# A change to a kernel

A Trainium2 kernel in raw Bass. Each change is traced through the code before it is run; then its result is given, and at the end why.

## The inputs

From the reference program:

~~~python
kernel_name = 'mk_adj_resnorm_d1_adj_r2_3b2b76'
_drawn_inputs = setup_inputs
def setup_inputs(seed: int=0):
    np.random.seed(seed)
    _w = jnp.asarray
    def _rec_inputs():
        import jax
        import jax.numpy as jnp
        _gk = jax.random.key(seed)
        x = -0.0002422 + 1 * jax.random.normal(jax.random.fold_in(_gk, 1), (128, 64, 512), jnp.float32)
        _a = jax.random.bernoulli(jax.random.fold_in(_gk, 2), 0.125, (128, 64, 64))
        _a = jnp.logical_or(_a, jnp.swapaxes(_a, -1, -2))
        _a = jnp.logical_or(_a, jnp.eye(64, dtype=bool))
        adj = _a.astype(jnp.int32)
        return (x, adj)
    x, adj = _rec_inputs()
    def _L0_gnn_setup():
        import jax, jax.numpy as jnp
        import numpy as np
        IN_DIM = 512
        OUT_DIM = 512
        BATCH = 128
        NUM_OBJS = 100
        key = jax.random.key(seed)
        k1, k2, k3, k4, k5 = jax.random.split(key, 5)
        stdv = 1.0 / np.sqrt(OUT_DIM)
        feature = jax.random.normal(k1, (BATCH, NUM_OBJS, IN_DIM), dtype=jnp.float32)
        graph = jax.random.randint(k2, (BATCH, NUM_OBJS, NUM_OBJS), 0, 2, dtype=jnp.int32)
        weight = jax.random.uniform(k3, (IN_DIM, OUT_DIM), dtype=jnp.float32, minval=-stdv, maxval=stdv)
        wq = jax.random.uniform(k4, (IN_DIM, OUT_DIM), dtype=jnp.float32, minval=-stdv, maxval=stdv)
        wk = jax.random.uniform(k5, (IN_DIM, OUT_DIM), dtype=jnp.float32, minval=-stdv, maxval=stdv)
        return {'feature': feature, 'graph': graph, 'weight': weight, 'wq': wq, 'wk': wk}
    _L0_gnn_all = _L0_gnn_setup()
    _L0_gnn_in = {k: v for k, v in _L0_gnn_all.items() if k in ('weight', 'wq', 'wk')}
    del _L0_gnn_all
    return {'x': x, 'adj': adj, 'L0_gnn_weight': _L0_gnn_in['weight'], 'L0_gnn_wq': _L0_gnn_in['wq'], 'L0_gnn_wk': _L0_gnn_in['wk']}
def setup_inputs(seed=0):
    import zlib
    import numpy as np
    out = dict(_drawn_inputs(seed))
    spreads = {}
    factors = {}
    for name, (base, spread) in spreads.items():
        noise = np.random.default_rng([zlib.crc32(name.encode()), seed]).standard_normal(out[name].shape)
        drawn = base * np.exp(spread * noise) if base else spread * noise
        out[name] = jnp.asarray(drawn.astype(out[name].dtype))
    for name, factor in factors.items():
        out[name] = (out[name] * factor).astype(out[name].dtype)
    return out
~~~

## The kernel

This version passes the check below. Parts that the changes do not touch are left out, as marked.

~~~python
from contextlib import ExitStack
import concourse.bass as bass
from concourse import mybir
ALU = mybir.AluOpType
ACT = mybir.ActivationFunctionType
AX_X = mybir.AxisListType.X
F32 = mybir.dt.float32
F32R = mybir.dt.float32r
I32 = mybir.dt.int32
P = 128
Q = 32
EPS = 1e-5
HIGH, LOW = 0, 1
def gnn_layer(nc: bass.Bass, x, adj, weight, wq, wk, out):
    B, N, D = x.shape
    C = D // P
    R = 4
    TB = P // N
    GB = R * TB
    ROWS = R * P
    G = B // GB
    H = C // 2
    W = D // 2
# ... lines 24 to 31 left out
    with ExitStack() as ctx:
        def sb(name, shape, dt=F32):
            return ctx.enter_context(nc.sbuf_tensor(name, shape, dt))
        def sem(name):
            return ctx.enter_context(nc.semaphore(name))
# ... lines 37 to 42 left out
        parts = sb("parts", [P, 6, D])
# ... lines 44 to 74 left out
        product = [ctx.enter_context(nc.psum_tensor(f"product{i}", [P, D], F32)) for i in range(4)]
        raw_logits = ctx.enter_context(nc.psum_tensor("raw_logits", [P, R, 2, P], F32))
        attended = [ctx.enter_context(nc.psum_tensor(f"attended{i}", [P, D], F32)) for i in range(2)]
# ... lines 78 to 96 left out
        z_done, z_kept, z_added = sem("z_done"), sem("z_kept"), sem("z_added")
        z_high, z_low, z_low_pool = sem("z_high"), sem("z_low"), sem("z_low_pool")
        t_added, t_high, t_low = sem("t_added"), sem("t_high"), sem("t_low")
        m_kept = sem("m_kept")
        m_added, m_sums_high, m_sums_low = sem("m_added"), sem("m_sums_high"), sem("m_sums_low")
        v_ready, v_high, v_low = sem("v_ready"), sem("v_high"), sem("v_low")
        logits_ready = sem("logits_ready")
        folded = sem("folded")
        compared, mask_ready, masked = sem("compared"), sem("mask_ready"), sem("masked")
        max_ready, shifted = sem("max_ready"), sem("shifted")
        exp_ready, total_ready, inverse_ready = sem("exp_ready"), sem("total_ready"), sem("inverse_ready")
        probs_ready = sem("probs_ready")
        blocks_high, blocks_low = sem("blocks_high"), sem("blocks_low")
        out_ready = sem("out_ready")
        residual_added = sem("residual_added")
        stats_ready, moments_ready = sem("stats_ready"), sem("moments_ready")
        var_ready, rstd_ready, mean_ready = sem("var_ready"), sem("rstd_ready"), sem("mean_ready")
        shift_ready = sem("shift_ready")
        normalised, normalised_end = sem("normalised"), sem("normalised_end")
        def halves_before(g):
            return 2 * g - 2
        FIRST_TILES = (1, 2, 3, 0)
        Z_ORDER = (1, 2, 6, 5, 7, 4, 3)
        T_ORDER = (1, 2, 0, 3)
        A11, A21, A12, A22 = range(4)
        LEFT = {1: A11, 2: A12, 4: A22, 5: 4, 6: 5, 7: 6, 3: 7}
        RIGHT_SUM = {5: 0, 6: 1, 7: 2, 4: 3}
        Z_BANK = {1: 0, 6: 0, 7: 0, 4: 0, 2: 1, 5: 2, 3: 2}
        V_BANK = (1, 0, 2, 3)
        FIRST_V_BANK = (0, 1, 2, 3)
        def z_place(k, g):
            return 7 * (g - 1) + Z_ORDER.index(k) + 1
        def z_block(s, J, n):
            return zT[:, J * H:(J + 1) * H, s, n * W:(n + 1) * W]
        def two_rows(flat):
            return flat.rearrange("p (j n) -> p j n", n=W)
        FIRST_UNITS = ((1, 0), (1, 1), (2, 0), (2, 1), (3, 0), (3, 1), (1, 2), (2, 2), (3, 2), (1, 3), (2, 3), (3, 3))
        TURN_WQ_AFTER = (3, 2)
        END_BANKS = (attended[0], attended[1], product[0], product[1], attended[0])
        END = R - 1
        END_V_BANKS = (product[3], product[2])
        HALF_ROWS = (slice(0, D // 2), slice(D // 2, D))
        m_banks = [raw_logits[:, 0:2].rearrange("p r s n -> p (r s n)"),
                   raw_logits[:, 2:4].rearrange("p r s n -> p (r s n)"), attended[0][:], attended[1][:]]
        def load_tiles(queue, quadrants, first, last, loaded):
            blocks_of = slice(first * C, (last + 1) * C)
            for q in quadrants:
                queue.dma_start(x_quads[q * Q:(q + 1) * Q, blocks_of], x_cols[0, q, :, blocks_of]).then_inc(loaded, 16)
        def load_w(queue, quadrants, h):
            for q in quadrants:
                queue.dma_start(w_raw[q * Q:(q + 1) * Q, h * H:(h + 1) * H],
                                w_rows[q, :, h * H:(h + 1) * H]).then_inc(w_loaded[h], 16)
        def load_front(queue, quadrants):
            load_tiles(queue, quadrants, 1, 1, x_tile1_loaded)
            load_w(queue, quadrants, 0)
        def turned_wq(j):
            return m_banks[j].rearrange("p (b k a) -> p b k a", b=C, a=Q)
        def wq_columns(j, s):
            return wqT[:, :, s].rearrange("p b (k q a) -> p b k q a", k=C, q=C)[:, :, :, j]
        def steps(engine, step):
            step(0, 0, 0, first=True)
            step(1, 0, 1, second=True)
            with engine.Fori(0, (G - 4) // 2) as i:
                step(2 * i + 2, i + 1, 0)
                step(2 * i + 3, i + 1, 1)
            step(G - 2, (G - 2) // 2, 0)
            step(G - 1, (G - 1) // 2, 1, last=True)
        block = ctx.enter_context(nc.Block())
        @block.sync
        def _(sp):
            def load_quads(dst, src, loaded):
                for q in range(C):
                    sp.dma_start(dst[q * Q:(q + 1) * Q], src[q]).then_inc(loaded, 16)
            def load_turned(g):
                if g == 0:
                    sp.wait_ge(tile_turned, R)
                else:
                    sp.wait_ge(turned, halves_before(g) + 2)
                load_quads(x_quads[:], x_cols[g + 1], x_quads_loaded)
            def load_rows(g):
                slot = g % 2
                sp.wait_ge(stored[slot], 16 * (g // 2 + 1))
                sp.dma_start(x_sb[:, slot], x_rows[g]).then_inc(x_loaded[slot], 16)
            def store(g):
                sp.wait_ge(normalised, R * (g + 1))
                sp.dma_start(out_rows[g], x_sb[:, g % 2]).then_inc(stored[g % 2], 16)
            for slot in range(2):
# ... lines 184 to 212 left out
            for r in range(R):
                if r < END:
                    sp.wait_ge(normalised, R * (G - 1) + r + 1)
                else:
                    sp.wait_ge(normalised_end, 1)
                sp.dma_start(out_rows[G - 1, :, r], x_sb[:, 1, r]).then_inc(stored[1], 16)
# ... lines 219 to 221 left out
        def _(pe):
            def split_product(bank, stationary, moving, chunks=range(C), starts=True, last=C - 1, goes_on=False):
                for c in chunks:
                    for s, t in ((HIGH, HIGH), (HIGH, LOW), (LOW, HIGH)):
                        mm = nc.tensor.matmul(bank, stationary(c, s), moving(c, t),
                                              start=(starts and c == 0 and s == t), stop=(c == last and s == LOW),
                                              skip_group_check=goes_on)
                return mm
            def right(k, slot, kk, t):
                if k in RIGHT_SUM:
                    return t_split[:, RIGHT_SUM[k], kk, t, :]
                c = kk if k == 1 else H + kk
                n = 1 if k == 3 else 0
                return xT[:, slot, c, t, n * W:(n + 1) * W]
            def z_product(g, slot, k):
                if k in RIGHT_SUM:
                    pe.wait_ge(t_low, 4 * (g - 1) + T_ORDER.index(RIGHT_SUM[k]) + 1)
                for j in range(H):
                    mm = split_product(product[Z_BANK[k]][:, j * W:(j + 1) * W],
                                       lambda c, s: m_split[:, LEFT[k], c, s, j * P:(j + 1) * P],
                                       lambda c, s: right(k, slot, c, s), chunks=range(H), starts=k in (1, 2, 5) and j == 0,
                                       last=H - 1, goes_on=True)
                mm.then_inc(z_done, 1)
            def v_tile(slot, r, banks=V_BANK):
                split_product(product[banks[r]][:], lambda c, s: xT[:, slot, c, s, r * P:(r + 1) * P],
                              lambda c, s: w_split[:, c, s, :]).then_inc(v_ready, 1)
            def logits_of(g, slot, first=False):
                for r in range(R):
                    if first and r == 0:
                        pe.wait_ge(first_z_low, C)
                        pe.wait_ge(m_kept, H)
                    elif not first and r % H == 0:
                        pe.wait_ge(z_low, 2 * (g - 1) + r // H + 1)
                        pe.wait_ge(z_low_pool, 2 * (g - 1) + r // H + 1)
                    rows = slice(r * P, (r + 1) * P)
                    for c in range(C):
                        nc.tensor.matmul(raw_logits[:, r], zT[:, c, HIGH, rows], xT[:, slot, c, :, rows],
                                         start=(c == 0), stop=False)
                        mm = nc.tensor.matmul(raw_logits[:, r, HIGH], zT[:, c, LOW, rows],
                                              xT[:, slot, c, HIGH, rows], start=False, stop=(c == C - 1))
                mm.then_inc(logits_ready, 1)
            def v_end_half(h):
                split_product(END_V_BANKS[h][:, HALF_ROWS[h]], lambda c, s: xT[:, 1, c, s, END * P:(END + 1) * P],
                              lambda c, s: w_split[:, c, s, HALF_ROWS[h]]).then_inc(v_ready, 1)
# ... lines 266 to 288 left out
            def turn_wq(j):
                pe.wait_ge(wq_loaded[j // H], 16)
                for b in range(C):
                    mm = nc.tensor.transpose(m_banks[j][:, b * P:(b + 1) * P],
                                             wq_raw[:, j].rearrange("p (o b) -> p b o", b=C)[:, b], identity[:])
                mm.then_inc(wq_turned, 1)
            def idle_products(n):
                for _ in range(n):
                    nc.tensor.matmul(product[1][:], blocks[:, HIGH, 0, :],
                                     blocks[:, HIGH].rearrange("p r n -> p (r n)"), start=True, stop=True)
            pe.wait_ge(blocks_cleared, 1)
            idle_products(16)
            for r, c in FIRST_UNITS:
                if c == 0:
                    pe.wait_ge(tile_low, r)
                if c < H:
                    pe.wait_ge(w_low, c + 1)
                else:
                    pe.wait_ge(w_low_pool, c - H + 1)
                mm = split_product(product[FIRST_V_BANK[r]][:], lambda c, s: xT[:, 0, c, s, r * P:(r + 1) * P],
# ... lines 309 to 319 left out
                              lambda c, s: wqT[:, c, s, :]).then_inc(m_ready, 1)
            pe.wait_ge(tile_low, R)
            def first_left(c, i, s):
                block = (A11, A21, A12, A22)[2 * (c // H) + i // H]
                return m_split[:, block, c % H, s, (i % H) * P:(i % H + 1) * P]
            def first_step():
                for i in range(C):
                    if i > 0:
                        pe.wait_ge(v_low, i)
                    for c in range(C):
                        if i == 0:
                            pe.wait_ge(m_low, c + 1)
                        mm = split_product(product[i][:], lambda c, s: first_left(c, i, s),
                                           lambda c, s: xT[:, 0, c, s, :], chunks=[c])
                    mm.then_inc(first_z_ready, 1)
                pe.wait_ge(first_z_low, 1)
                v_tile(0, 0, FIRST_V_BANK)
                logits_of(0, 0, first=True)
            def step(g, half, slot, first=False, second=False, last=False):
                if first:
                    first_step()
                    return
                pe.wait_ge(turned_low, halves_before(g) + 2)
                pe.wait_ge(v_low, R if second else R * g - R + 2)
                z_product(g, slot, 1)
                z_product(g, slot, 2)
                if second:
                    pe.wait_ge(m_sums_low, H)
                pe.wait_ge(z_kept, 3 * (g - 1) + 1)
                z_product(g, slot, 6)
                pe.wait_ge(v_low, R * g - R + 3)
                z_product(g, slot, 5)
                pe.wait_ge(z_kept, 3 * (g - 1) + 2)
                z_product(g, slot, 7)
                for r in (0, 1):
                    attend(g - 1, r)
                pe.wait_ge(z_kept, 3 * (g - 1) + 3)
                z_product(g, slot, 4)
                for r in (2, 3):
                    attend(g - 1, r)
                pe.wait_ge(z_added, 3 * (g - 1) + 2)
                z_product(g, slot, 3)
                if last:
                    end_of(g, slot)
                    return
                pe.wait_ge(z_added, 3 * (g - 1) + 1)
                v_tile(slot, 0)
                logits_of(g, slot)
                v_tile(slot, 1)
                v_tile(slot, 2)
                v_tile(slot, 3)
            def end_of(g, slot):
# ... lines 372 to 385 left out
                for h in range(2):
                    attend_end(END, R + h, HALF_ROWS[h])
            steps(pe, step)
        @block.scalar
        def _(act):
            def turn_high(u, s, h, dst):
                act.wait_ge(turned, u + 1)
                nc.scalar.copy(dst[:, h * H:(h + 1) * H, HIGH, :], halfT[:, s]).then_inc(turned_high, 1)
            def tile_part(r, n):
                act.wait_ge(tile_turned, n + 1)
                nc.scalar.copy(xT[:, 0, :, HIGH, r * P:(r + 1) * P], tileT[:, r]).then_inc(tile_high, 1)
            def wq_part(j):
                act.wait_ge(wq_turned, j + 1)
                nc.scalar.copy(wq_columns(j, HIGH), turned_wq(j)).then_inc(wq_high, 1)
            def wk_part(j):
                act.wait_ge(wk_turned, j + 1)
                nc.scalar.copy(wkT[:, :, HIGH, j * P:(j + 1) * P], wk_turned_chunk[j]).then_inc(wk_high, 1)
            def w_part(c):
                act.wait_ge(w_loaded[c // H], 16 * C)
                nc.scalar.copy(w_split[:, c, HIGH, :], w_raw[:, c, :]).then_inc(w_high, 1)
            def m_part(j):
                act.wait_ge(m_ready, j + 1)
                nc.scalar.copy(m_split[:, 2 * (j // H):2 * (j // H) + 2, j % H, HIGH, :],
                               two_rows(m_banks[j])).then_inc(m_high, 1)
            def keep_m(k):
                act.wait_ge(m_ready, k + 1)
                act.wait_ge(wk_low, k + 1)
                nc.scalar.copy(parts[:, k], m_banks[k]).then_inc(m_kept, 1)
            def m_sums_part(k):
                act.wait_ge(m_added, 4 * k + 4)
                nc.scalar.copy(m_split[:, 4:8, k, HIGH, :], m_sums[k]).then_inc(m_sums_high, 1)
            def keep(g, i, k):
                act.wait_ge(z_done, z_place(k, g))
                nc.scalar.copy(parts[:, i], product[0][:]).then_inc(z_kept, 1)
            def added_part(g, i, J, n):
                act.wait_ge(z_added, 3 * (g - 1) + i + 1)
                nc.scalar.copy(z_block(HIGH, J, n), two_rows(parts[:, 3 + i])).then_inc(z_high, 1)
            def z21_part(g):
                act.wait_ge(z_done, z_place(4, g))
                nc.scalar.copy(z_block(HIGH, 1, 0), two_rows(product[0][:])).then_inc(z_high, 1)
            def first_z_part(i):
                act.wait_ge(first_z_ready, i + 1)
                nc.scalar.copy(zT[:, i, HIGH, :], product[i][:]).then_inc(first_z_high, 1)
            def t_part(g, i):
                act.wait_ge(t_added, 4 * (g - 1) + i + 1)
                nc.scalar.copy(t_split[:, i, :, HIGH, :], t_raw[:, i]).then_inc(t_high, 1)
            def v_part(g, r, n=None):
                act.wait_ge(v_ready, R * g + (r if n is None else n) + 1)
                bank = (V_BANK if n is None else FIRST_V_BANK)[r]
                nc.scalar.copy(v[:, r, HIGH, :], product[bank][:]).then_inc(v_high, 1)
            def v_end_part(h):
                act.wait_ge(v_ready, R * G + h)
                nc.scalar.copy(v[:, END, HIGH, HALF_ROWS[h]], END_V_BANKS[h][:, HALF_ROWS[h]]).then_inc(v_high, 1)
            def normalise_tile(slot, r):
                nc.scalar.activation(x_sb[:, slot, r, :], x_sb[:, slot, r, :], ACT.Identity, bias=shift[:, r:r + 1],
                                     scale=rstd[:, r:r + 1]).then_inc(normalised, 1)
            def normalise(g, slot):
                act.wait_ge(shift_ready, g + 1)
                for r in range(R):
                    normalise_tile(slot, r)
            load_front(act, (2, 3))
            tile_part(1, 0)
            w_part(0)
# ... lines 449 to 451 left out
            w_part(2)
            w_part(3)
            wq_part(0)
            wk_part(0)
            for j in range(1, C):
                wq_part(j)
            v_part(0, FIRST_TILES[0], 0)
            wk_part(1)
            v_part(0, FIRST_TILES[1], 1)
            v_part(0, FIRST_TILES[2], 2)
            wk_part(2)
            wk_part(3)
            tile_part(0, 3)
            for j in range(H):
                m_part(j)
                keep_m(j)
            for j in range(H, C):
                m_part(j)
            def step(g, half, slot, first=False, second=False, last=False):
                def turn_part(h):
                    turn_high(halves_before(g + 1) + h, h, h, xT[:, 1 - slot])
                def t_parts(tiles):
                    for i in tiles:
                        t_part(g + 1, i)
                if first:
                    m_sums_part(0)
                    first_z_part(0)
                    m_sums_part(1)
                    first_z_part(1)
                    first_z_part(2)
                    turn_part(0)
                    turn_part(1)
                    first_z_part(3)
                    v_part(g, FIRST_TILES[3], 3)
                    t_parts(T_ORDER[0:1])
                    keep(g + 1, 0, 1)
                    t_parts(T_ORDER[1:3])
                else:
                    act.wait_ge(logits_ready, g)
                    act.wait_ge(v_ready, R * g)
                    if second:
                        keep(g, 2, 7)
                        added_part(g, 0, 0, 0)
                        turn_part(0)
                    else:
                        if not last:
                            turn_part(0)
                        keep(g, 0, 1)
                        if not last:
                            turn_part(1)
                        added_part(g, 0, 0, 0)
                        keep(g, 1, 6)
                        keep(g, 2, 7)
                    added_part(g, 1, 1, 1)
                    z21_part(g)
                    if not last and not second:
                        t_parts(T_ORDER[0:2])
                    added_part(g, 2, 0, 1)
                    if not last and not second:
                        t_parts(T_ORDER[2:4])
                    if second:
                        turn_part(1)
                    act.wait_ge(out_ready, R * g)
                    v_part(g, 0)
                    normalise(g - 1, 1 - slot)
                    if not last:
                        v_part(g, 1)
                act.wait_ge(shifted, g + 1)
                nc.scalar.activation(logits[:], logits[:], ACT.Exp).then_inc(exp_ready, 1)
                if first:
                    keep(g + 1, 1, 6)
                    act.wait_ge(blocks_cleared, 1)
                act.wait_ge(probs_ready, g + 1)
                for t in range(TB):
                    nc.scalar.copy(blocks[t * N:(t + 1) * N, HIGH, :, t * N:(t + 1) * N],
                                   probs[t * N:(t + 1) * N]).then_inc(blocks_high, 1)
                if first:
                    t_parts(T_ORDER[3:4])
                if second:
                    v_part(g, 2)
                    t_parts(T_ORDER)
                    v_part(g, 3)
                if last:
                    v_part(g, 1)
                    v_part(g, 2)
                    v_end_part(0)
                    v_end_part(1)
                elif not first and not second:
                    v_part(g, 2)
                    v_part(g, 3)
            steps(act, step)
            for r in range(END):
                act.wait_ge(shift_ready, G + r)
                normalise_tile(1, r)
        @block.vector
        def _(dve):
            def turn(u, h, src, first=False):
                if not first:
                    dve.wait_ge(turned_low, u - 1)
                nc.vector.transpose(halfT[:, h].rearrange("p b (k a) -> p b k a", a=Q),
                                    src.rearrange("p k (b c) -> p b k c", c=Q)[:, h * H:(h + 1) * H]).then_inc(turned, 1)
            def turn_tile(r, loaded):
                dve.wait_ge(loaded, 16 * C)
                nc.vector.transpose(tileT[:, r].rearrange("p b (k a) -> p b k a", a=Q),
                                    x_quads[:, C * r:C * r + C].rearrange("p k (b c) -> p b k c", c=Q)
                                    ).then_inc(tile_turned, 1)
            def tile_part(r, n):
                dve.wait_ge(tile_high, n + 1)
                rows = slice(r * P, (r + 1) * P)
                nc.vector.tensor_tensor(xT[:, 0, :, LOW, rows], tileT[:, r], xT[:, 0, :, HIGH, rows].bitcast(F32),
                                        ALU.subtract).then_inc(tile_low, 1)
            def wq_part(j):
                dve.wait_ge(wq_high, j + 1)
                nc.vector.tensor_tensor(wq_columns(j, LOW), turned_wq(j), wq_columns(j, HIGH).bitcast(F32),
                                        ALU.subtract).then_inc(wq_low, 1)
            def turn_wk(j):
                dve.wait_ge(wk_loaded[j], 16 * C)
                nc.vector.transpose(wk_turned_chunk[j].rearrange("p b (k a) -> p b k a", a=Q),
                                    wk_quads[:, C * j:C * j + C].rearrange("p k (c b) -> p b k c", c=Q)
                                    ).then_inc(wk_turned, 1)
            def wk_part(j):
                dve.wait_ge(wk_high, j + 1)
                cols = slice(j * P, (j + 1) * P)
                nc.vector.tensor_tensor(wkT[:, :, LOW, cols], wk_turned_chunk[j],
                                        wkT[:, :, HIGH, cols].bitcast(F32), ALU.subtract).then_inc(wk_low, 1)
            def low_part(split, whole):
                return nc.vector.tensor_tensor(split[:, LOW, :], whole, split[:, HIGH, :].bitcast(F32), ALU.subtract)
            def m_part(j):
                dve.wait_ge(m_high, j + 1)
                if j < H:
                    dve.wait_ge(m_kept, j + 1)
                place = slice(2 * (j // H), 2 * (j // H) + 2)
                nc.vector.tensor_tensor(m_split[:, place, j % H, LOW, :], two_rows(m_banks[j]),
                                        m_split[:, place, j % H, HIGH, :].bitcast(F32), ALU.subtract).then_inc(m_low, 1)
            def add_m(k):
                near, far, sums = parts[:, k], m_banks[H + k], m_sums[k]
                dve.wait_ge(m_kept, k + 1)
                dve.wait_ge(m_ready, H + k + 1)
                dve.wait_ge(wk_low, C)
                nc.vector.tensor_tensor(sums[:, 0], near[:, W:D], far[:, W:D], ALU.add).then_inc(m_added, 1)
                nc.vector.tensor_tensor(sums[:, 2], near[:, 0:W], near[:, W:D], ALU.subtract).then_inc(m_added, 1)
                dve.wait_ge(m_added, 4 * k + 1)
                nc.vector.tensor_tensor(sums[:, 1], sums[:, 0], near[:, 0:W], ALU.subtract).then_inc(m_added, 1)
                dve.wait_ge(m_added, 4 * k + 3)
                nc.vector.tensor_tensor(sums[:, 3], far[:, 0:W], sums[:, 1], ALU.subtract).then_inc(m_added, 1)
            def m_sums_part(k):
                dve.wait_ge(m_sums_high, k + 1)
                nc.vector.tensor_tensor(m_split[:, 4:8, k, LOW, :], m_sums[k], m_split[:, 4:8, k, HIGH, :].bitcast(F32),
                                        ALU.subtract).then_inc(m_sums_low, 1)
            def add_up(g, i, k, kept):
                dve.wait_ge(z_done, z_place(k, g))
                dve.wait_ge(z_kept, 3 * (g - 1) + kept + 1)
                nc.vector.tensor_tensor(parts[:, 3 + i], product[Z_BANK[k]][:], parts[:, kept],
                                        ALU.add).then_inc(z_added, 1)
            def z21_part(g):
                dve.wait_ge(z_high, C * (g - 1) + 3)
                nc.vector.tensor_tensor(z_block(LOW, 1, 0), two_rows(product[0][:]), z_block(HIGH, 1, 0).bitcast(F32),
                                        ALU.subtract).then_inc(z_low, 1)
            def z12_part(g):
                dve.wait_ge(z_high, C * (g - 1) + 4)
                nc.vector.tensor_tensor(z_block(LOW, 0, 1), two_rows(parts[:, 5]), z_block(HIGH, 0, 1).bitcast(F32),
                                        ALU.subtract).then_inc(z_low, 1)
            def first_z_part(i):
                dve.wait_ge(first_z_high, i + 1)
                low_part(zT[:, i], product[i][:]).then_inc(first_z_low, 1)
            def w_part(c):
                dve.wait_ge(w_high, c + 1)
                low_part(w_split[:, c], w_raw[:, c, :]).then_inc(w_low, 1)
            def v_part(g, r, n=None):
                dve.wait_ge(v_high, R * g + (r if n is None else n) + 1)
                low_part(v[:, r], product[(V_BANK if n is None else FIRST_V_BANK)[r]][:]).then_inc(v_low, 1)
            def add_residual(g, slot, r):
                dve.wait_ge(out_ready, R * g + r + 1)
                nc.vector.tensor_tensor(x_sb[:, slot, r, :], attended[r % 2][:], x_sb[:, slot, r, :],
                                        ALU.add).then_inc(residual_added, 1)
            def take_stats(g, slot, r):
                dve.wait_ge(residual_added, R * g + r + 1)
                nc.vector.bn_stats(stats[:, r, :], x_sb[:, slot, r, :]).then_inc(stats_ready, 1)
            def v_end_part(h):
                dve.wait_ge(v_high, R * G + h)
                nc.vector.tensor_tensor(v[:, END, LOW, HALF_ROWS[h]], END_V_BANKS[h][:, HALF_ROWS[h]],
                                        v[:, END, HIGH, HALF_ROWS[h]].bitcast(F32), ALU.subtract).then_inc(v_low, 1)
            def add_residual_end(r, n, cols=slice(0, D)):
                dve.wait_ge(out_ready, R * (G - 1) + n)
                nc.vector.tensor_tensor(x_sb[:, 1, r, cols], END_BANKS[n - 1][:, cols], x_sb[:, 1, r, cols],
                                        ALU.add).then_inc(residual_added, 1)
            def aggregate_end(r):
                dve.wait_ge(stats_ready, R * (G - 1) + r + 1)
                aggregate([r])
            def aggregate(tiles):
                for r in tiles:
                    nc.vector.bn_aggr(moments[:, r, :], stats[:, r, :]).then_inc(moments_ready, 1)
            def make_mask(g):
                nc.vector.tensor_scalar(linked[:], adj_sb[:, bass.ts(g, R)], 0.0, None,
                                        ALU.not_equal).then_inc(compared, 1)
                dve.wait_ge(compared, g + 1)
                nc.vector.transpose(mask[:].rearrange("m r n -> m (r n)"),
                                    linked[:].rearrange("m r n -> m (r n)")).then_inc(mask_ready, 1)
            def fold_and_mask(g):
                dve.wait_ge(logits_ready, g + 1)
                for t in range(TB):
                    nc.vector.tensor_reduce(logits[t * N:(t + 1) * N],
                                            raw_logits[t * N:(t + 1) * N].rearrange("p r s n -> p r n s")
                                            [:, :, t * N:(t + 1) * N], AX_X, ALU.add).then_inc(folded, 1)
                dve.wait_ge(folded, 2 * g + 2)
                dve.wait_ge(mask_ready, g + 1)
                nc.vector.scalar_tensor_tensor(out=logits[:], in0=logits[:], scalar=0.0, in1=mask[:],
                                               op0=ALU.max, op1=ALU.mult).then_inc(masked, 1)
            def subtract_max(g):
                dve.wait_ge(masked, g + 1)
                nc.vector.tensor_reduce(neg_max[:], logits[:], AX_X, ALU.max, negate=True).then_inc(max_ready, 1)
                dve.wait_ge(max_ready, g + 1)
                nc.vector.tensor_tensor(logits[:], logits[:], neg_max[:].unsqueeze(2).broadcast_to([P, R, N]),
                                        ALU.add).then_inc(shifted, 1)
            def softmax(g, first):
                dve.wait_ge(exp_ready, g + 1)
                nc.vector.tensor_reduce(total[:], logits[:], AX_X, ALU.add).then_inc(total_ready, 1)
                dve.wait_ge(total_ready, g + 1)
                nc.vector.reciprocal(inverse[:], total[:]).then_inc(inverse_ready, 1)
                if not first:
                    dve.wait_ge(blocks_high, 2 * g)
                dve.wait_ge(inverse_ready, g + 1)
                nc.vector.tensor_tensor(probs[:], logits[:], inverse[:].unsqueeze(2).broadcast_to([P, R, N]),
                                        ALU.mult).then_inc(probs_ready, 1)
            def blocks_part(g):
                dve.wait_ge(probs_ready, g + 1)
                for t in range(TB):
                    dve.wait_ge(blocks_high, 2 * g + t + 1)
                    place = slice(t * N, (t + 1) * N)
                    nc.vector.tensor_tensor(blocks[place, LOW, :, place], probs[place],
                                            blocks[place, HIGH, :, place].bitcast(F32),
                                            ALU.subtract).then_inc(blocks_low, 1)
# ... lines 684 to 697 left out
            turn_wk(1)
            v_part(0, FIRST_TILES[0], 0)
            wk_part(1)
            turn_wk(2)
            v_part(0, FIRST_TILES[1], 1)
            wk_part(2)
            turn_wk(3)
            v_part(0, FIRST_TILES[2], 2)
            wk_part(3)
            tile_part(0, 3)
            for j in range(C):
                m_part(j)
            def turn_half(g, h, first=False):
                dve.wait_ge(x_quads_loaded, 16 * C * (g + 1))
                if first:
                    dve.wait_ge(tile_low, R)
                else:
                    dve.wait_ge(t_added, 4 * g)
                turn(halves_before(g + 1) + h, h, x_quads[:], first)
            def rest(g):
                fold_and_mask(g)
                subtract_max(g)
                v_part(g, 1)
                softmax(g, False)
                blocks_part(g)
                v_part(g, 2)
                make_mask(g + 1)
                v_part(g, 3)
            def first_step():
                for k in range(H):
                    add_m(k)
                for k in range(H):
                    m_sums_part(k)
                turn_half(0, 0, True)
                first_z_part(0)
                turn_half(0, 1, True)
                for i in range(1, C):
                    first_z_part(i)
                dve.wait_ge(adj_loaded, 16 * 8)
                make_mask(0)
                v_part(0, FIRST_TILES[3], 3)
                fold_and_mask(0)
                subtract_max(0)
                softmax(0, True)
                blocks_part(0)
            def second_step():
                add_up(1, 0, 2, 0)
                dve.wait_ge(x_loaded[0], 16)
                for r in (0, 1):
                    add_residual(0, 0, r)
                add_up(1, 1, 5, 2)
                turn_half(1, 0)
                for r in (2, 3):
                    add_residual(0, 0, r)
                z21_part(1)
                add_up(1, 2, 3, 1)
                take_stats(0, 0, 0)
                z12_part(1)
                turn_half(1, 1)
                for r in range(1, R):
                    take_stats(0, 0, r)
                dve.wait_ge(stats_ready, R)
                make_mask(1)
                aggregate(range(R))
                v_part(1, 0)
            def step(g, half, slot, last=False):
                if not last:
                    turn_half(g, 0)
                    turn_half(g, 1)
                rest(g - 1)
                add_up(g, 0, 2, 0)
                dve.wait_ge(x_loaded[1 - slot], 16 * (half + slot))
                for r in (0, 1):
                    add_residual(g - 1, 1 - slot, r)
                take_stats(g - 1, 1 - slot, 0)
                add_up(g, 1, 5, 2)
                take_stats(g - 1, 1 - slot, 1)
                for r in (2, 3):
                    add_residual(g - 1, 1 - slot, r)
                z21_part(g)
                add_up(g, 2, 3, 1)
                for r in (2, 3):
                    take_stats(g - 1, 1 - slot, r)
                dve.wait_ge(stats_ready, R * g)
                z12_part(g)
                aggregate(range(R))
                if not last:
                    v_part(g, 0)
            first_step()
            second_step()
            with dve.Fori(0, (G - 4) // 2) as i:
                step(2 * i + 2, i + 1, 0)
                step(2 * i + 3, i + 1, 1)
            step(G - 2, (G - 2) // 2, 0)
            step(G - 1, (G - 1) // 2, 1, last=True)
            fold_and_mask(G - 1)
            subtract_max(G - 1)
            softmax(G - 1, False)
            v_part(G - 1, 0)
            blocks_part(G - 1)
            v_part(G - 1, 1)
            dve.wait_ge(x_loaded[1], 16 * (G // 2))
            add_residual_end(0, 1)
            v_part(G - 1, 2)
            add_residual_end(1, 2)
            take_stats(G - 1, 1, 0)
# ... lines 804 to 824 left out
        def _(pool):
            nc.gpsimd.memset(blocks[:].bitcast(F32), 0.0).then_inc(blocks_cleared, 1)
            nc.gpsimd.memset(identity[:], 1.0).then_inc(identity_ready, 1)
            pool.wait_ge(identity_ready, 1)
            nc.gpsimd.affine_select(identity[:], identity[:], pattern=[[-1, P]], compare_op=ALU.is_equal, fill=0.0,
                                    base=0, channel_multiplier=1).then_inc(identity_ready, 1)
            for constant, value in ((eps, EPS), (minus_half, -0.5), (minus_one, -1.0)):
                nc.gpsimd.memset(constant[:], value).then_inc(constants_ready, 1)
            pool.wait_ge(constants_ready, 3)
            for c in range(H, C):
                pool.wait_ge(w_high, c + 1)
                nc.gpsimd.tensor_tensor(w_split[:, c, LOW, :], w_raw[:, c, :], w_split[:, c, HIGH, :].bitcast(F32),
                                        ALU.subtract).then_inc(w_low_pool, 1)
            def turn_low(u, h, slot):
                pool.wait_ge(turned_high, u + 1)
                nc.gpsimd.tensor_tensor(xT[:, slot, h * H:(h + 1) * H, LOW, :], halfT[:, h],
                                        xT[:, slot, h * H:(h + 1) * H, HIGH, :].bitcast(F32),
                                        ALU.subtract).then_inc(turned_low, 1)
            def scale_of(n, tiles):
                nc.gpsimd.tensor_tensor(var_eps[:, tiles], moments[:, tiles, 1], eps[:, tiles],
                                        ALU.add).then_inc(var_ready, 1)
                pool.wait_ge(var_ready, n)
                nc.gpsimd.tensor_tensor(rstd[:, tiles], var_eps[:, tiles], minus_half[:, tiles],
                                        ALU.pow).then_inc(rstd_ready, 1)
            def scale_and_shift(n, tiles):
                scale_of(n, tiles)
                pool.wait_ge(rstd_ready, n)
                nc.gpsimd.tensor_tensor(mean_rstd[:, tiles], moments[:, tiles, 0], rstd[:, tiles],
                                        ALU.mult).then_inc(mean_ready, 1)
                pool.wait_ge(mean_ready, n)
                nc.gpsimd.tensor_tensor(shift[:, tiles], mean_rstd[:, tiles], minus_one[:, tiles],
                                        ALU.mult).then_inc(shift_ready, 1)
            def added_part(g, i, high, J, n):
                pool.wait_ge(z_high, C * (g - 1) + high)
                nc.gpsimd.tensor_tensor(z_block(LOW, J, n), two_rows(parts[:, 3 + i]), z_block(HIGH, J, n).bitcast(F32),
                                        ALU.subtract).then_inc(z_low_pool, 1)
            def x_block(h, n):
                return halfT[:, h, :, n * W:(n + 1) * W]
            def add_t(g, i, first):
                in0, in1, after = ((x_block(0, 1), x_block(0, 0), 0), (x_block(1, 1), t_raw[:, 0], 1),
                                   (x_block(1, 1), x_block(0, 1), 0), (x_block(1, 0), t_raw[:, 1], 2))[i]
                if not first:
                    pool.wait_ge(t_low, 4 * (g - 2) + T_ORDER.index(i) + 1)
                elif i == 0:
                    pool.wait_ge(wk_turned, C)
                if after:
                    pool.wait_ge(t_added, 4 * (g - 1) + after)
                nc.gpsimd.tensor_tensor(t_raw[:, i], in0, in1, ALU.subtract).then_inc(t_added, 1)
            def t_part(g, i):
                pool.wait_ge(t_high, 4 * (g - 1) + T_ORDER.index(i) + 1)
                nc.gpsimd.tensor_tensor(t_split[:, i, :, LOW, :], t_raw[:, i], t_split[:, i, :, HIGH, :].bitcast(F32),
                                        ALU.subtract).then_inc(t_low, 1)
            def step(g, half, slot, first=False, second=False, last=False):
                if not last and not second:
                    for h in range(2):
                        turn_low(halves_before(g + 1) + h, h, 1 - slot)
                def scales():
                    pool.wait_ge(moments_ready, R * g)
                    pool.wait_ge(v_high, R * g - R + 2)
                    scale_and_shift(g, slice(0, R))
                if second:
                    added_part(g, 0, 1, 0, 0)
                    turn_low(halves_before(g + 1), 0, 1 - slot)
                    added_part(g, 1, 2, 1, 1)
                    turn_low(halves_before(g + 1) + 1, 1, 1 - slot)
                    scales()
                if first or second:
                    for i in (0, 1, 2):
                        add_t(g + 1, i, first)
                    if second:
                        add_t(g + 1, 3, first)
                    for i in T_ORDER[0:3]:
                        t_part(g + 1, i)
                    if first:
                        add_t(g + 1, 3, first)
                    t_part(g + 1, 3)
                    return
                added_part(g, 0, 1, 0, 0)
                if not last:
                    for i in (0, 1):
                        add_t(g + 1, i, first)
                added_part(g, 1, 2, 1, 1)
                if not last:
                    for i in (2, 3):
                        add_t(g + 1, i, first)
                    for i in T_ORDER[0:2]:
                        t_part(g + 1, i)
                scales()
                if not last:
                    for i in T_ORDER[2:4]:
                        t_part(g + 1, i)
            steps(pool, step)
            for r in range(R):
                pool.wait_ge(moments_ready, R * (G - 1) + r + 1)
                if r == 0:
                    pool.wait_ge(v_high, R * (G - 1) + 2)
                if r < END:
                    scale_and_shift(G + r, slice(r, r + 1))
                else:
                    scale_of(G + r, slice(r, r + 1))
_INS = ["x", "adj", "L0_gnn_weight", "L0_gnn_wq", "L0_gnn_wk"]
def kernel(**inputs):
    import numpy as _np
    import concourse.bacc as _bacc
    from concourse import mybir as _mybir
    from concourse.bass_utils import run_bass_kernel_spmd as _run
    nc = _bacc.Bacc("TRN2", target_bir_lowering=False, num_devices=1)
    arrays, args = {}, []
    for name in _INS:
        a = _np.ascontiguousarray(inputs[name])
        arrays[f"in_{name}"] = a
        args.append(nc.dram_tensor(f"in_{name}", a.shape, _mybir.dt.from_np(a.dtype), kind="ExternalInput").ap())
    result = nc.dram_tensor("out", inputs["x"].shape, _mybir.dt.from_np(_np.dtype("float32")),
                            kind="ExternalOutput").ap()
    gnn_layer(nc, *args, result)
    return _run(nc, [arrays], core_ids=[0]).results[0]["out"]
~~~

## The check

Each version is built for the chip and then run in the instruction-level simulator with its race detector on. The run must end, and the outputs must be finite and agree with the reference within bounds. A version can fail by a data race, a semaphore race, a deadlock, NaN or inf, wrong values, a read of memory that it has not written, or a refusal by the build. The simulator fills memory that was never written with NaN and refuses most reads of bytes that still belong to an earlier tile.

## Change 1, to the kernel above

~~~diff
--- before.py
+++ after.py
@@ -117,7 +117,7 @@
             return 2 * g - 2
         FIRST_TILES = (1, 2, 3, 0)
         Z_ORDER = (1, 2, 6, 5, 7, 4, 3)
-        T_ORDER = (1, 2, 0, 3)
+        T_ORDER = (1, 0, 2, 3)
         A11, A21, A12, A22 = range(4)
         LEFT = {1: A11, 2: A12, 4: A22, 5: 4, 6: 5, 7: 6, 3: 7}
         RIGHT_SUM = {5: 0, 6: 1, 7: 2, 4: 3}
@@ -156,9 +156,11 @@
         def steps(engine, step):
             step(0, 0, 0, first=True)
             step(1, 0, 1, second=True)
-            with engine.Fori(0, (G - 4) // 2) as i:
-                step(2 * i + 2, i + 1, 0)
-                step(2 * i + 3, i + 1, 1)
+            step(2, 1, 0, third=True)
+            step(3, 1, 1)
+            with engine.Fori(0, (G - 6) // 2) as i:
+                step(2 * i + 4, i + 2, 0)
+                step(2 * i + 5, i + 2, 1)
             step(G - 2, (G - 2) // 2, 0)
             step(G - 1, (G - 1) // 2, 1, last=True)
         block = ctx.enter_context(nc.Block())
@@ -335,7 +337,7 @@
                 pe.wait_ge(first_z_low, 1)
                 v_tile(0, 0, FIRST_V_BANK)
                 logits_of(0, 0, first=True)
-            def step(g, half, slot, first=False, second=False, last=False):
+            def step(g, half, slot, first=False, second=False, third=False, last=False):
                 if first:
                     first_step()
                     return
@@ -467,7 +469,7 @@
                 keep_m(j)
             for j in range(H, C):
                 m_part(j)
-            def step(g, half, slot, first=False, second=False, last=False):
+            def step(g, half, slot, first=False, second=False, third=False, last=False):
                 def turn_part(h):
                     turn_high(halves_before(g + 1) + h, h, h, xT[:, 1 - slot])
                 def t_parts(tiles):
@@ -483,39 +485,62 @@
                     turn_part(1)
                     first_z_part(3)
                     v_part(g, FIRST_TILES[3], 3)
-                    t_parts(T_ORDER[0:1])
+                    t_parts(T_ORDER[0:2])
                     keep(g + 1, 0, 1)
-                    t_parts(T_ORDER[1:3])
+                    t_parts(T_ORDER[2:3])
                 else:
                     act.wait_ge(logits_ready, g)
                     act.wait_ge(v_ready, R * g)
                     if second:
                         keep(g, 2, 7)
                         added_part(g, 0, 0, 0)
+                        added_part(g, 1, 1, 1)
                         turn_part(0)
+                        z21_part(g)
+                        turn_part(1)
+                        added_part(g, 2, 0, 1)
+                    elif third:
+                        keep(g, 0, 1)
+                        v_part(g - 1, 3)
+                        keep(g, 1, 6)
+                        turn_part(0)
+                        turn_part(1)
+                        keep(g, 2, 7)
+                        added_part(g, 0, 0, 0)
+                        act.wait_ge(shift_ready, g - 1)
+                        for r in (0, 1):
+                            normalise_tile(slot, r)
+                        z21_part(g)
+                        added_part(g, 1, 1, 1)
+                        for r in (2, 3):
+                            normalise_tile(slot, r)
+                        added_part(g, 2, 0, 1)
+                        t_parts(T_ORDER)
                     else:
+                        keep(g, 0, 1)
                         if not last:
                             turn_part(0)
-                        keep(g, 0, 1)
+                            turn_part(1)
+                        keep(g, 1, 6)
+                        added_part(g, 0, 0, 0)
+                        keep(g, 2, 7)
+                        added_part(g, 1, 1, 1)
+                        z21_part(g)
                         if not last:
-                            turn_part(1)
-                        added_part(g, 0, 0, 0)
-                        keep(g, 1, 6)
-                        keep(g, 2, 7)
-                    added_part(g, 1, 1, 1)
-                    z21_part(g)
-                    if not last and not second:
-                        t_parts(T_ORDER[0:2])
-                    added_part(g, 2, 0, 1)
-                    if not last and not second:
-                        t_parts(T_ORDER[2:4])
-                    if second:
-                        turn_part(1)
+                            t_parts(T_ORDER[0:2])
+                        added_part(g, 2, 0, 1)
+                        if not last:
+                            t_parts(T_ORDER[2:4])
                     act.wait_ge(out_ready, R * g)
                     v_part(g, 0)
-                    normalise(g - 1, 1 - slot)
+                    if second:
+                        t_parts(T_ORDER[0:2])
+                    else:
+                        normalise(g - 1, 1 - slot)
                     if not last:
                         v_part(g, 1)
+                    if second:
+                        t_parts(T_ORDER[2:4])
                 act.wait_ge(shifted, g + 1)
                 nc.scalar.activation(logits[:], logits[:], ACT.Exp).then_inc(exp_ready, 1)
                 if first:
@@ -529,8 +554,6 @@
                     t_parts(T_ORDER[3:4])
                 if second:
                     v_part(g, 2)
-                    t_parts(T_ORDER)
-                    v_part(g, 3)
                 if last:
                     v_part(g, 1)
                     v_part(g, 2)
@@ -714,15 +737,18 @@
                 else:
                     dve.wait_ge(t_added, 4 * g)
                 turn(halves_before(g + 1) + h, h, x_quads[:], first)
-            def rest(g):
+            def rest(g, last):
                 fold_and_mask(g)
                 subtract_max(g)
                 v_part(g, 1)
                 softmax(g, False)
                 blocks_part(g)
                 v_part(g, 2)
+                if not last:
+                    turn_half(g + 1, 0)
+                    turn_half(g + 1, 1)
+                v_part(g, 3)
                 make_mask(g + 1)
-                v_part(g, 3)
             def first_step():
                 for k in range(H):
                     add_m(k)
@@ -741,6 +767,7 @@
                 softmax(0, True)
                 blocks_part(0)
             def second_step():
+                make_mask(1)
                 add_up(1, 0, 2, 0)
                 dve.wait_ge(x_loaded[0], 16)
                 for r in (0, 1):
@@ -749,22 +776,18 @@
                 turn_half(1, 0)
                 for r in (2, 3):
                     add_residual(0, 0, r)
+                turn_half(1, 1)
                 z21_part(1)
                 add_up(1, 2, 3, 1)
                 take_stats(0, 0, 0)
                 z12_part(1)
-                turn_half(1, 1)
                 for r in range(1, R):
                     take_stats(0, 0, r)
                 dve.wait_ge(stats_ready, R)
-                make_mask(1)
                 aggregate(range(R))
                 v_part(1, 0)
-            def step(g, half, slot, last=False):
-                if not last:
-                    turn_half(g, 0)
-                    turn_half(g, 1)
-                rest(g - 1)
+            def step(g, half, slot, third=False, last=False):
+                rest(g - 1, last)
                 add_up(g, 0, 2, 0)
                 dve.wait_ge(x_loaded[1 - slot], 16 * (half + slot))
                 for r in (0, 1):
@@ -874,29 +897,32 @@
                 pool.wait_ge(t_high, 4 * (g - 1) + T_ORDER.index(i) + 1)
                 nc.gpsimd.tensor_tensor(t_split[:, i, :, LOW, :], t_raw[:, i], t_split[:, i, :, HIGH, :].bitcast(F32),
                                         ALU.subtract).then_inc(t_low, 1)
-            def step(g, half, slot, first=False, second=False, last=False):
+            def step(g, half, slot, first=False, second=False, third=False, last=False):
                 if not last and not second:
                     for h in range(2):
                         turn_low(halves_before(g + 1) + h, h, 1 - slot)
                 def scales():
                     pool.wait_ge(moments_ready, R * g)
-                    pool.wait_ge(v_high, R * g - R + 2)
+                    if not second:
+                        pool.wait_ge(normalised, R * g - R)
                     scale_and_shift(g, slice(0, R))
                 if second:
                     added_part(g, 0, 1, 0, 0)
                     turn_low(halves_before(g + 1), 0, 1 - slot)
                     added_part(g, 1, 2, 1, 1)
                     turn_low(halves_before(g + 1) + 1, 1, 1 - slot)
+                    for i in range(R):
+                        add_t(g + 1, i, first)
+                    for i in T_ORDER:
+                        t_part(g + 1, i)
                     scales()
-                if first or second:
+                    return
+                if first:
                     for i in (0, 1, 2):
                         add_t(g + 1, i, first)
-                    if second:
-                        add_t(g + 1, 3, first)
                     for i in T_ORDER[0:3]:
                         t_part(g + 1, i)
-                    if first:
-                        add_t(g + 1, 3, first)
+                    add_t(g + 1, 3, first)
                     t_part(g + 1, 3)
                     return
                 added_part(g, 0, 1, 0, 0)
~~~

### Trace

1. Inventory, in diff order.
 - `T_ORDER` becomes (1, 0, 2, 3): order and counts of `t_high` and `t_low`.
 - `steps`: step 2 is peeled with `third=True`, step 3 is peeled, and the loop covers the rest.
 - PE and Activation `step` take `third`.
 - Activation first: `t_parts` regrouped around `keep(g + 1, 0, 1)`.
 - Activation second: z parts and turns reordered, `normalise(0)` removed, `t_parts` moved, `v_part(g, 3)` removed.
 - Activation third: new branch on `parts`, `v`, `xT`, `x_sb`, `zT`, `t_split`.
 - Activation ordinary branch: keeps, turns and z parts reordered.
 - DVE: `turn_half(g + 1, …)` moves into `rest`; `make_mask(1)` and `turn_half(1, 1)` move earlier.
 - Pool: `scales` waits on `normalised` instead of `v_high`; the second and first branches are rearranged.

2. Trip counts. B=128, N=64, D=512 give C=4, H=2, W=256, R=4, GB=8, G=16. The loop runs (16-6)//2 = 5 trips: i=0 gives 4 and 5, i=4 gives 12 and 13. Steps 14 and 15 follow. Slots and halves match the old formula (step 2: half 1, slot 0). No step is lost.

3. Does the new `T_ORDER` leave a T buffer unprotected? `add_t(g, 0)` now waits for `t_low >= 4*(g-2)+2`, which is the old tile 0's low part. `add_t(g, 1)` needs the older `add_t(g-1, 3)` to have finished reading `t_raw[:, 1]`; its wait `t_added >= 4*(g-1)+1` requires all earlier T increments. For `t_split`, Activation's writes of step g+1 come after its `z21_part(g)`, whose wait reaches the sixth product. Products 6, 5, 7 and 4, the readers of t_split 1, 0, 2 and 3, are finished by then. PE uses `T_ORDER.index`, so its numbers follow the change: k=6 waits for 1 and k=5 for 2 on the first trip. Closed.

4. Does moving `v_part(1, 3)` into step 2 expose product[3]? Its wait is `v_ready >= 8`. `Z_BANK` uses banks 0, 1 and 2 only, so step 2's z products leave bank 3 alone. PE's first step 2 products need `v_low >= 6`, and product 5 in bank 2 needs `v_low >= 7`; neither needs tile 3. DVE takes it after `v_high >= 8`. The `attend` body is left out, but Activation reaches this part after only `keep(2, 0, 1)`, which needs `z_done >= 8`. No cycle appears in the printed lines.

5. Are DVE's early turns safe? At step 2, `turn_half(2, 0)` has u=4 and waits for `x_quads_loaded >= 192`, `t_added >= 8` and `turned_low >= 3`. Pool's second step issues all four `add_t(2, …)` before `scales`, so 8 is reached, and the old halfT half has been consumed. The third load of `x_quads` comes from sync lines that are left out. Whether sync stands at `store(0)` before that load cannot be read: `store(0)` now needs step 2's normalisation, which follows the turns on Activation. That possibility stays open.

6. Do shift, rstd and moments survive the delayed normalisation? Pool's scales at step 1 increment `shift_ready` to 1. Activation third waits for 1 and normalises `x_sb` slot 0, bringing `normalised` to 4. Pool's step 2 scales wait for `normalised >= 4` before replacing rstd and shift. DVE's step 2 `aggregate` replaces moments after `z12_part(2)`, which waits for `z_high >= 8`; that increment follows Activation's wait on `shift_ready`. Pool's old reads are therefore ordered first. Closed.

7. Do the `z_high` numbers still name the right block? There are three consumers:
 - Pool `added_part(g, 0, 1, 0, 0)` waits for 4*(g-1)+1, and `added_part(g, 1, 2, 1, 1)` for 4*(g-1)+2.
 - DVE `z21_part` waits for +3.
 - DVE `z12_part` waits for +4.

 Second step: Activation issues added 0, added 1, z21, added 2, giving 1, 2, 3, 4. This agrees. Ordinary steps, for example g=3: added 0 gives 9, added 1 gives 10, z21 gives 11, added 2 gives 12. This agrees as well.

 Third step, g=2: the new lines are `added_part(g, 0, 0, 0)`, two normalise tiles, `z21_part(g)`, then `added_part(g, 1, 1, 1)`, two normalise tiles, `added_part(g, 2, 0, 1)`. The values are 5 for block (0,0), 6 for block (1,0), 7 for block (1,1) and 8 for block (0,1). Blocks two and three are exchanged.

8. Who depends on 6? Pool's `step` accepts `third` but never tests it, so it runs the unchanged `added_part(2, 1, 2, 1, 1)` with `pool.wait_ge(z_high, C * (g - 1) + high)` = 6. It then reads `parts[:, 4]` and `z_block(HIGH, 1, 1)`. The value 6 is posted by the z21 copy, which writes only `z_block(HIGH, 1, 0)`. Activation's write of HIGH (1,1) posts 7.

 Could another wait close it? Pool's preceding items in step 2 are two `turn_low`, `added_part(2, 0, …)` waiting for 5, then `add_t(3, 0)` and `add_t(3, 1)` waiting on `t_low` and `t_added`. Those T counts come from step 1's work and Pool itself, while the turns precede all the z parts on Activation. None follows the (1,1) copy. Activation and Pool are separate streams which, by the Trainium skill's architecture overview, synchronise only through semaphores.

9. Is the `parts[:, 4]` read ordered either? DVE's `add_up(2, 1, 5, 2)` writes it, and Activation's `added_part(2, 1, …)` is where `z_added >= 5` is awaited. The z21 copy awaits only `z_done >= 13`; PE reaches product 4 without `z_added`. Thus Pool may also read `parts[:, 4]` while DVE has yet to write it. This is a second unordered pair from the same exchange.

10. Do the DVE consumers survive? `z21_part(2)` waits for 7, which includes the z21 copy at 6; `z12_part(2)` waits for 8. Both hold. Only Pool is misnumbered, once, at g=2. `z_high` is incremented by one engine in order, so the semaphore itself is unambiguous.

11. Weighing. The Pool read of `z_block(HIGH, 1, 1)` against the Activation write is unordered on every schedule in which step 2 is reached. Stale values there would also damage Z low parts, but the race comes first. The sync order from step 5 could hang the run in step 2 before the pair, but it rests on unseen lines. A data race between Activation and Pool in the peeled third step is forecast.

Verdict before the run: it fails with a data race (chance of passing: 4 in 100).

### Result

The version failed with a data race.

~~~text
RaceCondition: Single-core race (core 0)
READ(parts) without proper synchronization with prior op WRITE(parts) which is DVE instruction #102, but this READ is only synchronized with DVE instructions through #98.
Prior Instruction I-2764 : DVE TensorTensor wait:S[z_kept]>=R[DVE_tmp_2761] out=[dt.float32@parts_set+2048:[[3072, 128], [1, 512]]] in=[dt.float32@product2_set:[[512, 128], [1, 512]], dt.float32@parts_set+1024:[[3072, 128], [1, 512]]] op=AluOpType.add  update:S[z_added]++1
Current Instruction I-3210 :  PL TensorTensor wait:S[z_high]>=6 out=[dt.float32r@zT_set+2816:[[4096, 128], [1024, 2], [1, 256]]] in=[dt.float32@parts_set+2048:[[3072, 128], [1, 512]], dt.float32@zT_set+2304:[[4096, 128], [1024, 2], [1, 256]]] op=AluOpType.subtract  update:S[z_low_pool]++1
~~~

## Trying a fix

Steps 8 and 9 found this. Pool's `z_high` wait of 6 at g=2 admits the `parts[:, 4]` read (offset 2048) before DVE write #102; Pool is synchronised only through DVE #98. It must count 7, the (1,1) copy, which follows `z_added >= 5`.

~~~diff
--- before.py
+++ after.py
@@ -930,5 +930,5 @@
                     for i in (0, 1):
                         add_t(g + 1, i, first)
-                added_part(g, 1, 2, 1, 1)
+                added_part(g, 1, 3 if third else 2, 1, 1)
                 if not last:
                     for i in (2, 3):
~~~

At g=2 the wait becomes 7. Activation posts 7 only after awaiting DVE's sum and copying block (1,1), so both reads are ordered. Its path to 7 needs Pool's earlier turns and step 1 scales, but not this read, so no cycle appears. The failing read had already passed the step 2 turns, which makes the sync hang feared in step 5 unlikely. Later left-out lines remain the risk. Chance of passing: 86 in 100.

The patched version passed the check.

The run confirms that the patched count ends the race and that the left-out lines cause no failure; the patched version was not run on a chip. It cures the fault, keeps the exchanged order, and gives up only Pool's earlier start on block (1,1) at g=2. "It must count 7" holds only with that order: exchanging `z21_part(g)` and `added_part(g, 1, 1, 1)` in Activation's `third` branch would let 6 stand.

## Why change 1 failed

The deciding rule is in the code: a count names a block only if the producer's order matches the consumer's number. Before the change, Activation issued `added_part(g, 1, 1, 1)` before `z21_part(g)` in every step after step 0, which has neither, so Pool's number fitted. A chip is exposed too, since the Trainium skill's architecture overview orders engines only through semaphores; harm there is not run.

The trace in hindsight. The forecast of a data race was right. Steps 7 and 8 decided it; step 9 found the pair that the message reports. Step 11 put another pair in front, "A data race between Activation and Pool": the message names DVE and Pool, and the HIGH (1,1) pair is real in the code but unreported. Step 4 is false in "after only `keep(2, 0, 1)`": waits for `logits_ready` 2 and `v_ready` 8 also precede it. Steps 4 and 5 left questions open on left-out lines (`attend`, sync); the patched version shows no hang or race from either in the simulator. Step 9 also passed over the unseen `attend` between products 7 and 4, and the reported race shows that it did not order the pair.

To carry over. When a peeled or reordered step changes the order in which one engine increments a shared counter, list which block each value now names and compare it with every consumer's wait number on the other engines, including one that takes the new flag but does not use it.
